# Scan phase: seeding of the down and right passes moved from the Scalar engine to the Vector engine, with one seed semaphore per pass

A Trainium2 kernel in raw Bass, reviewed for correctness before it was run.

## The reference

~~~python
import numpy as np
import jax
import jax.numpy as jnp
def _softmax(x, axis=-1):
    return jax.nn.softmax(x, axis=axis)
def _gelu(x):
    return jax.nn.gelu(x, approximate=True)
def _silu(x):
    return jax.nn.silu(x)
def _sigmoid(x):
    return jax.nn.sigmoid(x)
def _layernorm(x, axis=-1, eps=1e-5):
    m = jnp.mean(x, axis=axis, keepdims=True)
    v = jnp.var(x, axis=axis, keepdims=True)
    return (x - m) / jnp.sqrt(v + eps)
def _scatter_add(tgt, idx, src, axis=0):
    return tgt.at[idx].add(src)
def _segment_sum(src, seg, n):
    return jax.ops.segment_sum(src, seg, n)
kernel_name = 'mk_conv_preact_d2_conv_nchw48_2c24cf'
def setup_inputs(seed: int = 0):
    np.random.seed(seed)
    _w = jnp.asarray
    def _rec_inputs():
        import jax
        import jax.numpy as jnp
        _gk = jax.random.key(seed)
        x = -0.0002221 + 1 * jax.random.normal(jax.random.fold_in(_gk, 1), (2, 48, 512, 512), jnp.float32)
        return x
    x = _rec_inputs()
    def _L0_conv_setup():
        import jax, jax.numpy as jnp
        import numpy as np
        from jax import lax
        DIM = 48
        HEADS = 8
        NBLK = 4
        DN = ('NCHW', 'OIHW', 'NCHW')
        EPS = 1e-12
        def _to_blocks(t, b, heads, c, h1, w1, N):
            t = t.reshape(b, heads, c, h1, N, w1, N)
            t = t.transpose(0, 1, 2, 4, 6, 3, 5)
            return t.reshape(b, heads, c * N * N, h1 * w1)
        def _from_blocks(t, b, heads, c, h1, w1, N):
            t = t.reshape(b, heads, c, N, N, h1, w1)
            t = t.transpose(0, 1, 2, 5, 3, 6, 4)
            return t.reshape(b, heads * c, h1 * N, w1 * N)
        key = jax.random.key(seed)
        ks = jax.random.split(key, 5)
        return {'x': jax.random.normal(ks[0], (2, DIM, 512, 512), dtype=jnp.float32), 'qkv_w': jax.random.normal(ks[1], (3 * DIM, DIM, 1, 1), dtype=jnp.float32) * 0.05, 'dw_w': jax.random.normal(ks[2], (3 * DIM, 1, 3, 3), dtype=jnp.float32) * 0.05, 'proj_w': jax.random.normal(ks[3], (DIM, DIM, 1, 1), dtype=jnp.float32) * 0.05, 'temperature': jnp.ones((HEADS, 1, 1), dtype=jnp.float32)}
    _L0_conv_all = _L0_conv_setup()
    _L0_conv_in = {k: v for k, v in _L0_conv_all.items() if k in ('qkv_w', 'dw_w', 'proj_w', 'temperature', )}
    del _L0_conv_all
    def _L1_conv_setup():
        import jax, jax.numpy as jnp
        import numpy as np
        B, C, H, W = (32, 48, 64, 128)
        K = 5
        def _conv1d(x, w, b):
            y = jax.lax.conv_general_dilated(x, w, window_strides=(1,), padding=[(2, 2)], dimension_numbers=('NCH', 'OIH', 'NCH'))
            return y + b[None, :, None]
        key = jax.random.key(seed)
        ks = jax.random.split(key, 7)
        s = 0.02
        return {'x': jax.random.normal(ks[0], (B, C, H, W), dtype=jnp.float32), 'down_w': jax.random.normal(ks[1], (C, C, K), dtype=jnp.float32) * s, 'down_b': jax.random.normal(ks[2], (C,), dtype=jnp.float32) * s, 'right_w': jax.random.normal(ks[3], (C, C, K), dtype=jnp.float32) * s, 'right_b': jax.random.normal(ks[4], (C,), dtype=jnp.float32) * s, 'left_w': jax.random.normal(ks[5], (C, C, K), dtype=jnp.float32) * s, 'left_b': jax.random.normal(ks[6], (C,), dtype=jnp.float32) * s}
    _L1_conv_all = _L1_conv_setup()
    _L1_conv_in = {k: v for k, v in _L1_conv_all.items() if k in ('down_w', 'down_b', 'right_w', 'right_b', 'left_w', 'left_b', )}
    del _L1_conv_all
    return {
        "x": x,
        "L0_conv_qkv_w": _L0_conv_in["qkv_w"],
        "L0_conv_dw_w": _L0_conv_in["dw_w"],
        "L0_conv_proj_w": _L0_conv_in["proj_w"],
        "L0_conv_temperature": _L0_conv_in["temperature"],
        "L1_conv_down_w": _L1_conv_in["down_w"],
        "L1_conv_down_b": _L1_conv_in["down_b"],
        "L1_conv_right_w": _L1_conv_in["right_w"],
        "L1_conv_right_b": _L1_conv_in["right_b"],
        "L1_conv_left_w": _L1_conv_in["left_w"],
        "L1_conv_left_b": _L1_conv_in["left_b"],
    }
def reference(x, L0_conv_qkv_w, L0_conv_dw_w, L0_conv_proj_w, L0_conv_temperature, L1_conv_down_w, L1_conv_down_b, L1_conv_right_w, L1_conv_right_b, L1_conv_left_w, L1_conv_left_b):
    import jax
    import jax.numpy as jnp
    def _L0_conv_ref(x, qkv_w, dw_w, proj_w, temperature):
        import jax, jax.numpy as jnp
        import numpy as np
        from jax import lax
        DIM = 48
        HEADS = 8
        NBLK = 4
        DN = ('NCHW', 'OIHW', 'NCHW')
        EPS = 1e-12
        def _to_blocks(t, b, heads, c, h1, w1, N):
            t = t.reshape(b, heads, c, h1, N, w1, N)
            t = t.transpose(0, 1, 2, 4, 6, 3, 5)
            return t.reshape(b, heads, c * N * N, h1 * w1)
        def _from_blocks(t, b, heads, c, h1, w1, N):
            t = t.reshape(b, heads, c, N, N, h1, w1)
            t = t.transpose(0, 1, 2, 5, 3, 6, 4)
            return t.reshape(b, heads * c, h1 * N, w1 * N)
        b, _, h, w = x.shape
        N = NBLK
        h_pad = -h % N
        w_pad = -w % N
        if h_pad or w_pad:
            x = jnp.pad(x, ((0, 0), (0, 0), (0, h_pad), (0, w_pad)), mode='reflect')
        h_after, w_after = (h + h_pad, w + w_pad)
        h1, w1 = (h_after // N, w_after // N)
        qkv = lax.conv_general_dilated(x, qkv_w, (1, 1), 'VALID', dimension_numbers=DN)
        qkv = lax.conv_general_dilated(qkv, dw_w, (1, 1), ((1, 1), (1, 1)), dimension_numbers=DN, feature_group_count=3 * DIM)
        q, k, v = jnp.split(qkv, 3, axis=1)
        c = DIM // HEADS
        q = _to_blocks(q, b, HEADS, c, h1, w1, N)
        k = _to_blocks(k, b, HEADS, c, h1, w1, N)
        v = _to_blocks(v, b, HEADS, c, h1, w1, N)
        q = q / jnp.maximum(jnp.linalg.norm(q, axis=-1, keepdims=True), EPS)
        k = k / jnp.maximum(jnp.linalg.norm(k, axis=-1, keepdims=True), EPS)
        attn = jnp.einsum('bhcn,bhdn->bhcd', q, k) * temperature
        attn = jax.nn.softmax(attn, axis=-1)
        out = jnp.einsum('bhcd,bhdn->bhcn', attn, v)
        out = _from_blocks(out, b, HEADS, c, h1, w1, N)
        out = lax.conv_general_dilated(out, proj_w, (1, 1), 'VALID', dimension_numbers=DN)
        return out[:, :, :h, :w]
    def _L1_conv_ref(x, down_w, down_b, right_w, right_b, left_w, left_b):
        import jax, jax.numpy as jnp
        import numpy as np
        B, C, H, W = (32, 48, 64, 128)
        K = 5
        def _conv1d(x, w, b):
            y = jax.lax.conv_general_dilated(x, w, window_strides=(1,), padding=[(2, 2)], dimension_numbers=('NCH', 'OIH', 'NCH'))
            return y + b[None, :, None]
        Bb, Cc, Hh, Ww = x.shape
        def step(w, b):
            def f(carry, inp):
                nxt = inp + _conv1d(carry, w, b)
                return (nxt, nxt)
            return f
        xs = jnp.moveaxis(x, 2, 0)
        d0 = xs[0]
        _, d_rest = jax.lax.scan(step(down_w, down_b), d0, xs[1:])
        D = jnp.concatenate([d0[None], d_rest], 0)
        seq = jnp.concatenate([D[Hh - 3::-1], D[Hh - 1:Hh]], 0)
        u0 = D[Hh - 1]
        _, u_rest = jax.lax.scan(step(down_w, down_b), u0, seq)
        U = jnp.concatenate([u0[None], u_rest], 0)[::-1]
        ws = jnp.moveaxis(jnp.moveaxis(U, 0, 2), 3, 0)
        r0 = ws[0]
        _, r_rest = jax.lax.scan(step(right_w, right_b), r0, ws[1:])
        R = jnp.concatenate([r0[None], r_rest], 0)
        l0 = R[Ww - 1]
        _, l_rest = jax.lax.scan(step(left_w, left_b), l0, R[Ww - 2::-1])
        L = jnp.concatenate([l0[None], l_rest], 0)[::-1]
        return jnp.moveaxis(L, 0, 3)
    def _gn(v, G=16, eps=1e-5):
        B_, C_, H_, W_ = v.shape
        g = v.reshape(B_, G, C_ // G, H_, W_)
        m = jnp.mean(g, axis=(2, 3, 4), keepdims=True)
        s = jnp.var(g, axis=(2, 3, 4), keepdims=True)
        return ((g - m) / jnp.sqrt(s + eps)).reshape(v.shape)
    def _ln_c(v, eps=1e-6):
        m = jnp.mean(v, axis=1, keepdims=True)
        s = jnp.var(v, axis=1, keepdims=True)
        return (v - m) / jnp.sqrt(s + eps)
    def _ln_t(v, eps=1e-5):
        m = jnp.mean(v, axis=-1, keepdims=True)
        s = jnp.var(v, axis=-1, keepdims=True)
        return (v - m) / jnp.sqrt(s + eps)
    def _to_tokens(v):
        B_, C_, H_, W_ = v.shape
        return v.reshape(B_, C_, H_ * W_).transpose(0, 2, 1)
    def _from_tokens(t, like):
        B_, C_, H_, W_ = like.shape
        return t.transpose(0, 2, 1).reshape(B_, C_, H_, W_)
    x = x + _L0_conv_ref(_gn(x), L0_conv_qkv_w, L0_conv_dw_w, L0_conv_proj_w, L0_conv_temperature)
    x = x + _L1_conv_ref(_gn(x), L1_conv_down_w, L1_conv_down_b, L1_conv_right_w, L1_conv_right_b, L1_conv_left_w, L1_conv_left_b)
    return x
_drawn_inputs = setup_inputs
def setup_inputs(seed=0):
    import zlib
    import numpy as np
    out = dict(_drawn_inputs(seed))
    spreads = {'L0_conv_temperature': (1.0, 0.6)}
    factors = {'L0_conv_qkv_w': 8.0,
     'L0_conv_dw_w': 8.0,
     'L0_conv_proj_w': 8.0,
     'L1_conv_right_b': 4.413,
     'L1_conv_left_b': 3.663,
     'L1_conv_down_b': 3.069}
    for name, (base, spread) in spreads.items():
        noise = np.random.default_rng([zlib.crc32(name.encode()), seed]).standard_normal(out[name].shape)
        drawn = base * np.exp(spread * noise) if base else spread * noise
        out[name] = jnp.asarray(drawn.astype(out[name].dtype))
    for name, factor in factors.items():
        out[name] = (out[name] * factor).astype(out[name].dtype)
    return out
~~~

## The kernel before

This version passed the check below.

Parts that the change does not touch are left out, as marked.

~~~python
from contextlib import ExitStack
import concourse.bass as bass
from concourse import mybir
F32 = mybir.dt.float32
F32R = mybir.dt.float32r
ALU = mybir.AluOpType
ACT = mybir.ActivationFunctionType
AX = mybir.AxisListType
B, C, H, W = 2, 48, 512, 512
HEADS = 8
HC = C // HEADS
N = 4
TOK = W // N
HD = HC * N * N
ODD = 64
PP = ODD + C
T = 16
G = H // T
NP = T // 2
NB = T // N
W2 = W // 2
K = 5
GN_EPS = 1e-5
WAYS = ("down", "up", "right", "left")
GROUP = C // 16
RUN = T * W
NV = HEADS * HD // 128
# ... lines 28 to 33 left out
def program(nc, x, wqkv, dwqkv, projT, temp, down_w, down_b, right_w, right_b, left_w, left_b,
            gstat, gsel, g112, ident, order, out):
    def dram(name, shape):
        return nc.dram_tensor(name, shape, F32).ap()
# ... lines 38 to 43 left out
    with ExitStack() as whole:
        def sem(name):
            return whole.enter_context(nc.semaphore(name))
        def keep(name, shape, dt=F32):
            return whole.enter_context(nc.sbuf_tensor(name, shape, dt))
# ... lines 49 to 55 left out
        with ExitStack() as before_scan:
            def until_scan(name, shape, dt=F32):
                return before_scan.enter_context(nc.sbuf_tensor(name, shape, dt))
# ... lines 59 to 75 left out
def attention(nc, sem, x, wqkv, dwqkv, gstat, gsel, g112, ident, weights, eye, g112_sb, sumsq, ones, gram_sb,
              v_blocks, scan_high, scan_low, scan_bias, scan_params):
    HQ = 2 * HEADS
    QKV = 3 * C
    NT = NB * G
    CASTS = N + 2
    EDGE = 64
    CH, FM = 2048, 512
    SLOTS = 4
    NCH = C * H * W // 128 // CH
    PER = CH // FM
    SMALL = 2 * FM
    NSMALL = C * H * W // 128 // SMALL
    FIRST_G, LAST_G = 1, 1 + NSMALL // NB
    MEAN_G, VAR_G, ROOT_G = LAST_G + 1, LAST_G + 3, G - 2
    NPARAM = 4 + 2 * 5 + 8 + 12
    def sample(b, f):
        return x[b].rearrange("c h w -> (c h w)").rearrange("(p n f) -> p n f", p=128, f=f)
    with ExitStack() as inner:
            def sbi(name, shape, dt=F32):
                return inner.enter_context(nc.sbuf_tensor(name, shape, dt))
            def psum(name, shape):
                return inner.enter_context(nc.psum_tensor(name, shape, F32))
# ... lines 99 to 149 left out
            MAIN, EDGES = 5, 4
# ... lines 151 to 154 left out
            def vt_at(slot, dy, lo, hi):
                return vt[:, slot, :, N * dy + lo:N * dy + hi, :]
            def qk_of(ps):
                return ps[:, :, 0:2 * C].rearrange("p d (h c) -> p h d c", c=HC)
            def v_of(ps):
                return ps[:, :, 2 * C:QKV].rearrange("p d (h c) -> p h d c", c=HC)
            def phases(tile, s, r):
# ... lines 162 to 164 left out
            with nc.Block() as block:
# ... lines 166 to 180 left out
                def _(sp):
                    def rows(n, shift, top, end):
                        if top and shift < 0:
                            return slice(1, N), slice(0, N - 1)
# ... lines 185 to 189 left out
                    def load_main(b, n, s, top=False, end=False):
                        for at, ch, nch, shift in ((0, 0, 32, -1), (32, 0, 32, 0), (64, 0, 32, 1), (96, 32, 16, -1), (112, 32, 16, 0)):
                            to, frm = rows(n, shift, top, end)
                            sp.dma_start(raw[at:at + nch, s, to], x[b, ch:ch + nch, frm]).then_inc(main_in[b][s], 16)
                    def load_edge(b, n, s, end=False):
                        to, frm = rows(n, 1, False, end)
# ... lines 196 to 242 left out
                def _(act):
# ... lines 244 to 255 left out
                    def v_block(b, n, g, i):
# ... lines 257 to 259 left out
                        act.wait_ge(vt_done[b], n + 1)
                        nc.scalar.copy(v_out[:, half, :, i % 2, :], vt_ps[:, 0:NV]).then_inc(vt_moved[b], 1)
                        if i % 2:
                            act.wait_ge(vt_moved[b], n + 1)
# ... lines 264 to 271 left out
                    def take(b, n, i, dy):
                        act.wait_ge(conv_done[b], N * n + dy + 1)
                        left = bank(dy, 0, 0, 3)
                        nc.scalar.copy(qk_at(i % 2, dy, 0, 3), qk_of(left))
                        nc.scalar.copy(vt_at(i % 2, dy, 0, 3), v_of(left)).then_inc(act_moved[b], 1)
                    def group(b, g, first=False, last=False):
                        for i in range(NB):
# ... lines 279 to 317 left out
                    for n, (taps, bias) in enumerate(weights):
                        for r in range(2):
                            act.dma_start(scan_bias[ODD * r:ODD * r + C, n:n + 1], bias).then_inc(scan_params, 16)
                            for shift in range(3):
                                for q in range(2):
# ... lines 323 to 441 left out
                def _(v):
# ... lines 443 to 462 left out
                    def add_spread(b):
# ... lines 464 to 467 left out
                        link(nc.vector.tensor_tensor(diff[:], diff[:], diff[:], ALU.mult))
                        nc.vector.tensor_tensor(mv[:, 1:2], mv[:, 1:2], diff[:], ALU.add).then_inc(mv_ready, 1)
                    def row_stats(b):
                        v.wait_ge(group_mv, b + 1)
                        sel = ps_sel.rearrange("p (l two) -> p l two", two=2)
                        nc.vector.tensor_scalar(var[:], sel[:, :, 1], GN_EPS, None, ALU.add).then_inc(var_ready, 1)
                        nc.vector.tensor_copy(mean0[:, :, b], sel[:, :, 0]).then_inc(stat_taken, 1)
                        v.wait_ge(stat_taken, 2 * b + 2)
                        nc.vector.tensor_scalar(negmean0[:, :, b], mean0[:, :, b], -1.0, None, ALU.mult).then_inc(negmean_ready, 1)
                    def scaled_taps(b):
                        v.wait_ge(var_ready, b + 1)
# ... lines 479 to 509 left out
                    for s in range(SLOTS):
                        v.wait_ge(chunk_used[s], NCH // SLOTS)
                    own_means()
                    add_spread(0)
# ... lines 514 to 547 left out
                    def add_squares(b, n, first):
# ... lines 549 to 551 left out
                        sums = sumsq[:, b].rearrange("p h d -> p (h d)")
                        nc.vector.tensor_tensor(sums, sums, sq[:], ALU.add).then_inc(squared[b], 1)
                    def group(b, g, first=False, last=False, sampled=False):
                        for i in range(NB):
# ... lines 556 to 619 left out
def attention_weights_and_mix(nc, sem, sumsq, ones, gram_sb, temp, eye, order, x, projT, attT, v_blocks, x1_scan, x1_stats, x1_mv):
    HQ = 2 * HEADS
    NM = N * N // 2
    NBANK = 4
    GROUPS = B * G
    with ExitStack() as ctx:
        def sb(name, shape):
            return ctx.enter_context(nc.sbuf_tensor(name, shape, F32))
        def psum(name, shape):
            return ctx.enter_context(nc.psum_tensor(name, shape, F32))
# ... lines 630 to 667 left out
        with nc.Block() as block:
# ... lines 669 to 831 left out
            def _(act):
# ... lines 833 to 843 left out
                def turned_out(n, s, i):
                    act.wait_ge(turn_done, n + 1)
                    nc.scalar.copy(turned[:, s, :, i, :], t_ps[:]).then_inc(turn_moved, 1)
                def group(j, s, first=False, early=False):
                    for i in range(NB):
# ... lines 849 to 874 left out
            def _(v):
# ... lines 876 to 884 left out
                for b in range(B):
# ... lines 886 to 893 left out
                    nc.vector.tensor_tensor(diag[:], eye[0:HD, 0:HD].unsqueeze(1).broadcast_to([HD, HEADS, HD]),
                                            to_all(by_kind[:, b, :, 1:2]), ALU.mult).then_inc(scaled, 1)
                    link(nc.vector.tensor_tensor(att[:], gram_sb[:, b], to_all(by_kind[:, b, :, 0:1]), ALU.mult))
                    v.wait_ge(spread, b + 1)
                    halves = att[:].rearrange("p (f h) d -> p f (h d)", f=2)
                    link(nc.vector.tensor_tensor(halves, halves, o_ps[0:HD, 0:2, 0:4 * HD], ALU.mult))
                    link(nc.vector.tensor_reduce(top[:, b], att[:], AX.X, ALU.max))
                    nc.vector.tensor_scalar(top[:, b], top[:, b], -1.0, None, ALU.mult).then_inc(negmax, 1)
                    v.wait_ge(exped, HEADS * (b + 1))
                    link(nc.vector.reciprocal(total[:, b], total[:, b]))
                    nc.vector.tensor_tensor(soft[:, :, HD:2 * HD], soft[:, :, HD:2 * HD], to_all(total[:, b].unsqueeze(2)),
                                            ALU.mult).then_inc(probs, 1)
                    v.wait_ge(transposed, b + 1)
                    nc.vector.tensor_copy(attT[:, b].rearrange("p (f k) d -> p f (k d)", f=3),
                                          o_ps[:, 0:3, 0:4 * HD]).then_inc(att_ready, 1)
                def sums(b, g, s, pair):
# ... lines 910 to 912 left out
                    nc.vector.tensor_tensor(
                        scan_t[:, s, q, low:NP:2].rearrange("p i (j two) -> p i j two", two=2),
                        o_ps[0:PP, bank:bank + 2].rearrange("p two (i j) -> p i j two", j=TOK),
                        res[:, s, low:NP:2, q:W:2].rearrange("p i (j two) -> p i j two", two=2),
                        ALU.add).then_inc(summed, 1)
                def stats(b, g, s, low, last):
                    j = G * b + g
# ... lines 920 to 946 left out
def scans(nc, sem, w_hi, w_lo, b_sb, mv, g112_sb, x1_scan, d_rows, u_cols, r_cols, l_rows):
    LP = W2
    RING = 16
    LEAD = 4
    LAG = 2
    AHEAD = 2
    HIS, LOS, SLOTS = 4, 2, 4
    TAPS_OF = {"down": 0, "up": 0, "right": 1, "left": 2}
    IN = {"down": 0, "up": 1, "right": 1, "left": 0}
    LOADS = {"down": 4, "up": 2, "right": 1, "left": 1}
    STORES = {"down": 1, "up": 2, "right": 1, "left": 4}
    KEPT = {"down": (0, 0), "up": (1, 1), "right": (1, 0), "left": (1, 1)}
    FIRST_RIGHT = 1 + 2 * B
    with ExitStack() as ctx:
        def sb(name, shape, dt=F32):
            return ctx.enter_context(nc.sbuf_tensor(name, shape, dt))
        def psum(name):
            return ctx.enter_context(nc.psum_tensor(name, [PP, SLOTS, B, LP], F32))
# ... lines 965 to 968 left out
        ring = sb("ring", [PP, RING, B, LP])
        gn1_scale, gn1_bias = sb("gn1_scale", [PP, B]), sb("gn1_bias", [PP, B])
        mean, var, root = sb("gn1_mean", [PP, B]), sb("gn1_var", [PP, B]), sb("gn1_root", [PP, B])
        off, gm = sb("gn1_off", [PP, B]), sb("gn1_gm", [PP, B])
        down_shift = sb("down_shift", [PP, B])
        ps, gn_ps = psum("scan_ps"), ctx.enter_context(nc.psum_tensor("gn1_ps", [PP, 2, B], F32))
        edges_clear, between_clear = sem("edges_clear"), sem("between_clear")
        mean_ready, group_mean, var_ready, group_var = (
            sem("gn1_mean_ready"), sem("gn1_group_mean"), sem("gn1_var_ready"), sem("gn1_group_var"))
        sum_ready, root_ready, scale_ready, gn1_step = (
            sem("gn1_sum_ready"), sem("gn1_root_ready"), sem("gn1_scale_ready"), sem("gn1_step"))
        slots_set, conv_done, low_done = sem("slots_set"), sem("conv_done"), sem("low_done")
        hi_ready, state_done, lo_ready = sem("hi_ready"), sem("state_done"), sem("lo_ready")
        act_seeded, dve_seeded = sem("act_seeded"), sem("dve_seeded")
        seeded = {"down": act_seeded, "up": dve_seeded, "right": act_seeded, "left": dve_seeded}
        loaded = {way: [sem(f"{way}_loaded{s}") for s in range(2)] for way in WAYS}
        stored = {way: [sem(f"{way}_stored{s}") for s in range(2)] for way in WAYS}
        laid = {way: sem(f"{way}_laid") for way in ("up", "left")}
        skipped_in, first_right = sem("skipped_in"), sem("first_right")
        def states0(way):
            return W * WAYS.index(way)
        def convs0(way):
            return (W - 1) * WAYS.index(way)
        def seeds0(way):
            return W * (WAYS.index(way) // 2)
        def arriving(way, s):
            return lines[IN[way]][:, s if way == "down" else 1 - s]
        def leaving(way, s):
            return lines[1 - IN[way]][:, s]
        def landed(way, g, s):
            return 8 * LOADS[way] * (g - s) + 16 * LOADS[way] * (1 - KEPT[way][s])
        def line(way, s, k, kept=False):
            if way == "down":
                return arriving(way, s).rearrange("p (b t n) -> p b t n", b=B, t=T)[:, :, x1_row(k)]
            if way == "right":
                return arriving(way, s).rearrange("p (b n t) -> p b n t", b=B, t=T)[:, :, :, k]
            at = T - 1 - k
            if kept and way == "up":
                back = T * s + k
                if back == 2 * T - 1:
# ... lines 1009 to 1012 left out
        def state(way, s, k):
            if way in laid:
                return ring[:, RING - 1 - k % RING]
            return leaving(way, s).rearrange("p (t b n) -> p t b n", b=B, t=T)[:, k % T]
        def high_of(k):
            return hi[:, k % HIS, :, 1:LP + 1]
        def low_of(k):
            return lo[:, k % LOS, :, 1:LP + 1]
        def arrived(engine, way, g, s, k, kept):
            if kept and KEPT[way][s]:
                if way == "up" and s == 1 and k == T - 1:
                    engine.wait_ge(skipped_in, 16)
            elif k == 0:
                engine.wait_ge(loaded[way][s], landed(way, g, s))
        def slot_free(engine, way, g, k, kept):
            if not (way == "down" and kept and k < SLOTS):
                engine.wait_ge(lo_ready, states0(way) + T * g + k - SLOTS + 1)
        def high_free(engine, way, g, k, first):
            if not (way == "down" and first and k < HIS):
                engine.wait_ge(state_done, states0(way) + T * g + k - HIS + 1)
        def load_down(queue, g, s, q):
            for b in range(B):
                queue.dma_start(arriving("down", s)[ODD * q:ODD * q + C].rearrange("p (b x) -> p b x", b=B)[:, b],
                                x1_groups(x1_scan, b)[:, bass.ds(g, 1), q].rearrange("c g f t n -> c (g f t n)")
                                ).then_inc(loaded["down"][s], 16)
        with nc.Block() as block:
            @block.sync
            def _(sp):
                def one(t, g):
                    return t[bass.ds(g, 1)]
                def load_up(g, s, last=False):
                    rows = arriving("up", s).rearrange("p (t x) -> p t x", t=T)
                    here = one(d_rows, g * -1 + (G - 1)).rearrange("g p t b n -> (g p) t (b n)")
                    before = one(d_rows, G - 1 if last else g * -1 + (G - 2)).rearrange("g p t b n -> (g p) t (b n)")
                    sp.dma_start(rows[:, 1:T], here[:, 0:T - 1]).then_inc(loaded["up"][s], 16)
                    sp.dma_start(rows[:, 0:1], before[:, T - 1:T]).then_inc(loaded["up"][s], 16)
                def load_right(g, s):
                    sp.dma_start(arriving("right", s), one(u_cols, g).rearrange("g p b h t -> (g p) (b h t)")
                                 ).then_inc(loaded["right"][s], 16)
                def load_left(g, s):
                    sp.dma_start(arriving("left", s), one(r_cols, g * -1 + (G - 1)).rearrange("g p t b n -> (g p) (t b n)")
                                 ).then_inc(loaded["left"][s], 16)
                def consumed(way, g):
                    sp.wait_ge(seeded[way], seeds0(way) + T * g - T)
                def store_rows(way, dst, g, s):
                    sp.wait_ge(state_done, states0(way) + T * g + T)
                    sp.dma_start(one(dst, g).rearrange("g p a b c -> (g p) (a b c)"), leaving(way, s)).then_inc(stored[way][s], 16)
                def all_laid(way, g):
                    sp.wait_ge(laid[way], (T // LEAD) * g + T // LEAD)
                def store_up(g, s):
                    for b in range(B):
                        tile = leaving("up", s).rearrange("p (b c x) -> p b c x", b=B, c=W // T)[:, b]
                        sp.dma_start(u_cols[:, :, b, bass.ds(g * -NP + NP * (G - 1), NP)].rearrange("c p h t -> p c (h t)"),
                                     tile).then_inc(stored["up"][s], 16)
                def store_left(g, s):
                    all_laid("left", g)
                    for b in range(B):
                        for r in range(2):
                            tile = leaving("left", s)[ODD * r:ODD * r + C].rearrange("p (b g x) -> p b g x", b=B, g=G)[:, b]
                            sp.dma_start(l_rows[b, :, :, r, bass.ds(g * -1 + (G - 1), 1)].rearrange("c g w h t -> c g (w h t)"),
                                         tile).then_inc(stored["left"][s], 16)
                def every_store(way):
                    for s in range(2):
                        sp.wait_ge(stored[way][s], 16 * STORES[way] * (G // 2))
                def first_columns():
                    return arriving("right", 0).rearrange("p (b h t) -> p b h t", b=B, t=T)
                def hand_on(s):
                    all_laid("up", G - 2 + s)
                    rest = leaving("up", s).rearrange("p (b c h t) -> p b c h t", b=B, c=W // T, t=T)
                    for b in range(B):
                        sp.dma_start(first_columns()[:, b, NP * (1 - s):NP * (2 - s)].rearrange("p h t -> p (h t)"),
                                     rest[:, b, 0].rearrange("p h t -> p (h t)")).then_inc(first_right, 16)
                for s in range(2):
                    sp.wait_ge(between_clear, s + 1)
                    load_down(sp, s, s, 0)
                with sp.Fori(1, G // 2) as i:
                    for s in range(2):
                        consumed("down", 2 * i + s)
                        for q in range(2):
                            load_down(sp, 2 * i + s, s, q)
                        store_rows("down", d_rows, 2 * i + s - 2, s)
                for s in range(2):
                    store_rows("down", d_rows, G - 2 + s, s)
                for s in range(2):
                    sp.wait_ge(stored["down"][s], 16 * (G // 2 - 1))
                sp.dma_start(skipped[:].rearrange("p b n -> p (b n)"),
                             one(d_rows, G - 3)[:, :, T - 1].rearrange("g p b n -> (g p) (b n)")).then_inc(skipped_in, 16)
                every_store("down")
                for s in range(2):
                    consumed("up", 2 + s)
                    load_up(2 + s, s)
                    all_laid("up", s)
                    store_up(s, s)
                with sp.Fori(2, G // 2 - 1) as i:
                    for s in range(2):
                        consumed("up", 2 * i + s)
                        load_up(2 * i + s, s)
                        all_laid("up", 2 * i + s - 2)
                        store_up(2 * i + s - 2, s)
                for s in range(2):
                    consumed("up", G - 2 + s)
                    load_up(G - 2 + s, s, last=s == 1)
                    all_laid("up", G - 4 + s)
                    store_up(G - 4 + s, s)
                sp.wait_ge(seeded["up"], seeds0("up") + T * (G - 1))
                for s in range(2):
                    sp.wait_ge(stored["up"][s], 16 * STORES["up"] * (G // 2 - 1))
                sp.dma_start(first_columns()[:, :, 2 * NP:], one(u_cols, 0)[:, :, :, 2 * NP:].rearrange("g p b h t -> (g p) b h t")
                             ).then_inc(first_right, 16)
                for s in range(2):
                    hand_on(s)
                    store_up(G - 2 + s, s)
                every_store("up")
                load_right(1, 1)
                with sp.Fori(1, G // 2) as i:
                    for s in range(2):
                        consumed("right", 2 * i + s)
                        load_right(2 * i + s, s)
                        store_rows("right", r_cols, 2 * i + s - 2, s)
                for s in range(2):
                    store_rows("right", r_cols, G - 2 + s, s)
                every_store("right")
                with sp.Fori(1, G // 2) as i:
                    for s in range(2):
                        consumed("left", 2 * i + s)
                        load_left(2 * i + s, s)
                        store_left(2 * i + s - 2, s)
                for s in range(2):
                    store_left(G - 2 + s, s)
                every_store("left")
            @block.tensor
            def _(pe):
                def slot(k):
                    return ps[:, k % SLOTS]
                def high_products(way, g, k):
                    pe.wait_ge(seeded[way], seeds0(way) + T * g + k + 1)
                    pe.wait_ge(hi_ready, states0(way) + T * g + k)
                    for shift in range(3):
                        last = nc.tensor.matmul(slot(k), w_hi[:, TAPS_OF[way], shift], hi[:, (k - 1) % HIS, :, shift:shift + LP],
                                                start=False, stop=False, skip_group_check=True)
                    last.then_inc(conv_done, 1)
                def low_products(way, g, k):
                    pe.wait_ge(hi_ready, states0(way) + T * g + k + 1)
                    for shift in range(3):
                        nc.tensor.matmul(slot(k), w_lo[:, TAPS_OF[way], shift], hi[:, (k - 1) % HIS, :, shift:shift + LP],
                                         start=False, stop=False, skip_group_check=True)
                    pe.wait_ge(lo_ready, states0(way) + T * g + k)
                    for shift in range(3):
                        last = nc.tensor.matmul(slot(k), w_hi[:, TAPS_OF[way], shift], lo[:, (k - 1) % LOS, :, shift:shift + LP],
                                                start=False, stop=shift == 2, skip_group_check=True)
                    last.then_inc(low_done, 1)
                def steps(way, g, first=False, last=False):
# ... lines 1165 to 1173 left out
                pe.wait_ge(edges_clear, 1)
                for j in range(SLOTS):
                    nc.tensor.matmul(slot(j), w_hi[:, 0, 0], hi[:, 0, :, 0:LP], start=True, stop=False, skip_group_check=True
                                     ).then_inc(slots_set, 1)
                for way in WAYS:
                    steps(way, 0, first=True)
                    with pe.Fori(1, G // 2 - 1) as i:
# ... lines 1181 to 1183 left out
            def _(v):
# ... lines 1185 to 1194 left out
                link(nc.vector.tensor_tensor(off[:], mean[:], gm[:], ALU.subtract))
                link(nc.vector.tensor_tensor(off[:], off[:], off[:], ALU.mult))
                nc.vector.tensor_tensor(var[:], mv[:, :, 1], off[:], ALU.add).then_inc(var_ready, 1)
                v.wait_ge(group_var, 1)
                nc.vector.tensor_scalar(var[:], gn_ps[:, 1, 0:B], GN_EPS, None, ALU.add).then_inc(sum_ready, 1)
                v.wait_ge(root_ready, 1)
                inverse_root(nc, link, gn1_scale[:], var[:], root[:])
                link(nc.vector.scalar_tensor_tensor(gn1_bias[:], gm[:], -1.0, gn1_scale[:], ALU.mult, ALU.mult))
                nc.vector.tensor_scalar(down_shift[:], gn1_bias[:], b_sb[:, 0:1], None, ALU.add).then_inc(scale_ready, 1)
                def seed(way, g, s, k, kept=False, bare=False):
                    arrived(v, way, g, s, k % T, kept)
                    slot_free(v, way, g - s, k, kept)
                    to, of = ps[:, k % SLOTS], line(way, s, k % T, kept)
                    if bare:
                        ins = nc.vector.tensor_copy(to, of)
                    else:
                        ins = nc.vector.tensor_scalar(to, of, b_sb[:, TAPS_OF[way]:TAPS_OF[way] + 1], None, ALU.add)
                    ins.then_inc(dve_seeded, 1)
                def steps(way, g, first=False, last=False):
                    for k in range(2 * T):
                        done = states0(way) + T * g + k
                        v.wait_ge(hi_ready, done + 1)
                        if not (first and k == 0):
                            v.wait_ge(low_done, convs0(way) + T * g + k)
                        if not (way == "down" and first and k < LOS):
                            v.wait_ge(state_done, done - LOS + 1)
                        nc.vector.tensor_tensor(low_of(k), ps[:, k % SLOTS], high_of(k), ALU.subtract).then_inc(lo_ready, 1)
                        if way in laid:
                            ahead = k + AHEAD
                            if ahead < 2 * T:
                                seed(way, g + ahead // T, ahead // T, ahead, first)
                            elif not last:
                                seed(way, g + ahead // T, ahead // T - 2, ahead - 2 * T)
                for way in WAYS:
                    if way in laid:
                        v.wait_ge(state_done, states0(way))
                        for k in range(AHEAD):
                            seed(way, 0, 0, k, True, k == 0)
                    steps(way, 0, first=True)
                    with v.Fori(1, G // 2 - 1) as i:
                        steps(way, 2 * i)
                    steps(way, G - 2, last=True)
            @block.gpsimd
            def _(pool):
                def room(way, g, s, k, kept):
                    if way in laid:
                        if k % LEAD == 0 and not (kept and T * s + k < RING):
                            pool.wait_ge(laid[way], (T // LEAD) * g + k // LEAD - (RING // LEAD - 1))
                    elif k == 0:
                        if not kept:
                            pool.wait_ge(stored[way][s], 8 * STORES[way] * (g - s))
                        elif way == "right":
                            pool.wait_ge(stored["up"][s], 16 * STORES["up"] * (G // 2))
                def steps(way, g, kept=False):
                    for k in range(2 * T):
                        s = k // T
                        room(way, g + s, s, k % T, kept)
                        pool.wait_ge(hi_ready, states0(way) + T * g + k + 1)
                        pool.wait_ge(lo_ready, states0(way) + T * g + k + 1)
                        nc.gpsimd.tensor_tensor(state(way, s, k), high_of(k), low_of(k), ALU.add).then_inc(state_done, 1)
                for s in range(2):
                    nc.gpsimd.memset(arriving("down", s)[32:64], 0.0).then_inc(between_clear, 1)
                pool.wait_ge(between_clear, 2)
                for way in WAYS:
                    steps(way, 0, True)
                    with pool.Fori(1, G // 2) as i:
                        steps(way, 2 * i)
            @block.scalar
            def _(act):
                def lay(way, s, k, j):
                    b, m = (j // 4, j % 4) if way == "up" else (j // 2, j % 2)
                    at = RING - LEAD - k % RING
                    if way == "left":
                        to = leaving(way, s).rearrange("p (b n t) -> p b n t", b=B, t=T)[:, b, :, T - LEAD - k + 2 * m:T - LEAD - k + 2 * m + 2]
                        return nc.scalar.copy(to, ring[:, at + 2 * m:at + 2 * m + 2, b].rearrange("p t n -> p n t"))
                    r, q = m // 2, m % 2
                    h = (T - LEAD - k) // 2
                    tile = leaving(way, s).rearrange("p (b c h m q) -> p b h c m q", b=B, c=W // T, h=NP, q=2)
                    rows = ring[ODD * q:ODD * q + C, at + r:at + LEAD:2, b]
                    return nc.scalar.copy(tile[ODD * r:ODD * r + C, b, h:h + LEAD // 2, :, :, q],
                                          rows.rearrange("p t (c m) -> p t c m", c=W // T))
                def lay_block(way, g, s, k, at, of):
                    n_ops = 8 if way == "up" else 4
                    if at == 0 and k == 0 and not (isinstance(g, int) and g < 2):
                        act.wait_ge(stored[way][s], 8 * STORES[way] * (g - s))
                    if at == 0:
                        act.wait_ge(state_done, states0(way) + T * g + k + LEAD)
                    for j in range((n_ops * at + of - 1) // of, (n_ops * (at + 1) + of - 1) // of):
                        ins = lay(way, s, k, j)
                        if j == n_ops - 1:
                            ins.then_inc(laid[way], 1)
                def seed(way, g, s, k, kept=False, bare=False):
                    arrived(act, way, g, s, k % T, kept)
                    slot_free(act, way, g - s, k, kept)
                    to, of = ps[:, k % SLOTS], line(way, s, k % T, kept)
                    if way == "down":
                        shift = gn1_bias if bare else down_shift
                        for b in range(B):
                            ins = nc.scalar.activation(to[:, b], of[:, b], ACT.Identity, bias=shift[:, b:b + 1], scale=gn1_scale[:, b:b + 1])
                    elif bare:
                        ins = nc.scalar.copy(to, of)
                    else:
                        ins = nc.scalar.activation(to, of, ACT.Identity, bias=b_sb[:, TAPS_OF[way]:TAPS_OF[way] + 1], scale=1.0)
                    ins.then_inc(act_seeded, 1)
                def behind(way, g, k):
                    at = k - LAG - LEAD - (k - LAG) % LEAD
                    gone, s = (g + at // T, at // T) if at >= 0 else (g - 1, 1)
                    for half in range(2):
                        lay_block(way, gone, s, at % T, 2 * ((k - LAG) % LEAD) + half, 2 * LEAD)
                def steps(way, g, first=False, last=False):
                    for k in range(2 * T):
                        if first and k == 0:
                            act.wait_ge(seeded[way], seeds0(way) + 1)
                        else:
                            act.wait_ge(conv_done, convs0(way) + T * g + k)
                        high_free(act, way, g, k, first)
                        nc.scalar.copy(high_of(k), ps[:, k % SLOTS]).then_inc(hi_ready, 1)
                        if way in laid:
                            if not (first and k < LEAD + LAG):
                                behind(way, g, k)
                        else:
                            ahead = k + AHEAD
                            if ahead < 2 * T:
                                seed(way, g + ahead // T, ahead // T, ahead, first)
                            elif not last:
                                seed(way, g + ahead // T, ahead // T - 2, ahead - 2 * T)
                for s in range(2):
                    act.wait_ge(between_clear, s + 1)
                    load_down(act, s, s, 1)
                act.wait_ge(sum_ready, 1)
                nc.scalar.activation(root[:], var[:], ACT.Sqrt).then_inc(root_ready, 1)
                act.wait_ge(edges_clear, 1)
                act.wait_ge(scale_ready, 1)
                act.wait_ge(slots_set, SLOTS)
                for way in WAYS:
                    if way not in laid:
                        if way == "right":
                            act.wait_ge(first_right, 16 * FIRST_RIGHT)
                        for k in range(AHEAD):
                            seed(way, 0, 0, k, True, k == 0)
                    steps(way, 0, first=True)
                    with act.Fori(1, G // 2 - 1) as i:
                        steps(way, 2 * i)
                    steps(way, G - 2, last=True)
                    if way in laid:
                        for k in range(2 * T, 2 * T + LEAD + LAG):
                            behind(way, G - 2, k)
def final_sum(nc, sem, x1_scan, l_rows, out):
    FP = 128
    NCH = B * C * G // FP
    with ExitStack() as ctx:
        def sb(name, shape):
            return ctx.enter_context(nc.sbuf_tensor(name, shape, F32))
# ... lines 1348 to 1357 left out
        with nc.Block() as block:
# ... lines 1359 to 1383 left out
            def _(v):
                def add(j, s, first):
                    v.wait_ge(x_in[s], 8 * (j - s) + 16)
                    v.wait_ge(l_in[s], 8 * (j - s) + 16)
# ... lines 1388 to 1426 left out
def kernel(**inputs):
# ... lines 1428 to 1447 left out
    args = {k: nc.dram_tensor(k, v.shape, mybir.dt.from_np(v.dtype), kind="ExternalInput").ap() for k, v in arrays.items()}
    out = nc.dram_tensor("out", (B, C, H, W), F32, kind="ExternalOutput").ap()
# ... lines 1450 to 1453 left out
~~~

## The change

All four scan directions now have their PSUM slots seeded by the Vector engine, so the Scalar engine is left with the high-part copies and the laying-out of rows. The down pass's group-norm scale and shift become one two-operand `tensor_scalar` per sample. Each direction gets its own `seeded` semaphore starting from zero, which removes the `seeds0` offsets. The waits on `slots_set` and `first_right` move with the work.

~~~diff
--- before.py
+++ after.py
@@ -978,20 +978,17 @@
         sum_ready, root_ready, scale_ready, gn1_step = (
             sem("gn1_sum_ready"), sem("gn1_root_ready"), sem("gn1_scale_ready"), sem("gn1_step"))
         slots_set, conv_done, low_done = sem("slots_set"), sem("conv_done"), sem("low_done")
         hi_ready, state_done, lo_ready = sem("hi_ready"), sem("state_done"), sem("lo_ready")
-        act_seeded, dve_seeded = sem("act_seeded"), sem("dve_seeded")
-        seeded = {"down": act_seeded, "up": dve_seeded, "right": act_seeded, "left": dve_seeded}
+        seeded = {way: sem(f"{way}_seeded") for way in WAYS}
         loaded = {way: [sem(f"{way}_loaded{s}") for s in range(2)] for way in WAYS}
         stored = {way: [sem(f"{way}_stored{s}") for s in range(2)] for way in WAYS}
         laid = {way: sem(f"{way}_laid") for way in ("up", "left")}
         skipped_in, first_right = sem("skipped_in"), sem("first_right")
         def states0(way):
             return W * WAYS.index(way)
         def convs0(way):
             return (W - 1) * WAYS.index(way)
-        def seeds0(way):
-            return W * (WAYS.index(way) // 2)
         def arriving(way, s):
             return lines[IN[way]][:, s if way == "down" else 1 - s]
         def leaving(way, s):
             return lines[1 - IN[way]][:, s]
@@ -1052,9 +1049,9 @@
                 def load_left(g, s):
                     sp.dma_start(arriving("left", s), one(r_cols, g * -1 + (G - 1)).rearrange("g p t b n -> (g p) (t b n)")
                                  ).then_inc(loaded["left"][s], 16)
                 def consumed(way, g):
-                    sp.wait_ge(seeded[way], seeds0(way) + T * g - T)
+                    sp.wait_ge(seeded[way], T * g - T)
                 def store_rows(way, dst, g, s):
                     sp.wait_ge(state_done, states0(way) + T * g + T)
                     sp.dma_start(one(dst, g).rearrange("g p a b c -> (g p) (a b c)"), leaving(way, s)).then_inc(stored[way][s], 16)
                 def all_laid(way, g):
@@ -1113,9 +1110,9 @@
                     consumed("up", G - 2 + s)
                     load_up(G - 2 + s, s, last=s == 1)
                     all_laid("up", G - 4 + s)
                     store_up(G - 4 + s, s)
-                sp.wait_ge(seeded["up"], seeds0("up") + T * (G - 1))
+                sp.wait_ge(seeded["up"], T * (G - 1))
                 for s in range(2):
                     sp.wait_ge(stored["up"][s], 16 * STORES["up"] * (G // 2 - 1))
                 sp.dma_start(first_columns()[:, :, 2 * NP:], one(u_cols, 0)[:, :, :, 2 * NP:].rearrange("g p b h t -> (g p) b h t")
                              ).then_inc(first_right, 16)
@@ -1144,9 +1141,9 @@
             def _(pe):
                 def slot(k):
                     return ps[:, k % SLOTS]
                 def high_products(way, g, k):
-                    pe.wait_ge(seeded[way], seeds0(way) + T * g + k + 1)
+                    pe.wait_ge(seeded[way], T * g + k + 1)
                     pe.wait_ge(hi_ready, states0(way) + T * g + k)
                     for shift in range(3):
                         last = nc.tensor.matmul(slot(k), w_hi[:, TAPS_OF[way], shift], hi[:, (k - 1) % HIS, :, shift:shift + LP],
                                                 start=False, stop=False, skip_group_check=True)
@@ -1204,13 +1201,17 @@
                 def seed(way, g, s, k, kept=False, bare=False):
                     arrived(v, way, g, s, k % T, kept)
                     slot_free(v, way, g - s, k, kept)
                     to, of = ps[:, k % SLOTS], line(way, s, k % T, kept)
-                    if bare:
+                    if way == "down":
+                        shift = gn1_bias if bare else down_shift
+                        for b in range(B):
+                            ins = nc.vector.tensor_scalar(to[:, b], of[:, b], gn1_scale[:, b:b + 1], shift[:, b:b + 1], ALU.mult, ALU.add)
+                    elif bare:
                         ins = nc.vector.tensor_copy(to, of)
                     else:
                         ins = nc.vector.tensor_scalar(to, of, b_sb[:, TAPS_OF[way]:TAPS_OF[way] + 1], None, ALU.add)
-                    ins.then_inc(dve_seeded, 1)
+                    ins.then_inc(seeded[way], 1)
                 def steps(way, g, first=False, last=False):
                     for k in range(2 * T):
                         done = states0(way) + T * g + k
                         v.wait_ge(hi_ready, done + 1)
@@ -1218,19 +1219,21 @@
                             v.wait_ge(low_done, convs0(way) + T * g + k)
                         if not (way == "down" and first and k < LOS):
                             v.wait_ge(state_done, done - LOS + 1)
                         nc.vector.tensor_tensor(low_of(k), ps[:, k % SLOTS], high_of(k), ALU.subtract).then_inc(lo_ready, 1)
-                        if way in laid:
-                            ahead = k + AHEAD
-                            if ahead < 2 * T:
-                                seed(way, g + ahead // T, ahead // T, ahead, first)
-                            elif not last:
-                                seed(way, g + ahead // T, ahead // T - 2, ahead - 2 * T)
+                        ahead = k + AHEAD
+                        if ahead < 2 * T:
+                            seed(way, g + ahead // T, ahead // T, ahead, first)
+                        elif not last:
+                            seed(way, g + ahead // T, ahead // T - 2, ahead - 2 * T)
+                v.wait_ge(slots_set, SLOTS)
                 for way in WAYS:
                     if way in laid:
                         v.wait_ge(state_done, states0(way))
-                        for k in range(AHEAD):
-                            seed(way, 0, 0, k, True, k == 0)
+                    elif way == "right":
+                        v.wait_ge(first_right, 16 * FIRST_RIGHT)
+                    for k in range(AHEAD):
+                        seed(way, 0, 0, k, True, k == 0)
                     steps(way, 0, first=True)
                     with v.Fori(1, G // 2 - 1) as i:
                         steps(way, 2 * i)
                     steps(way, G - 2, last=True)
@@ -1282,57 +1285,32 @@
                     for j in range((n_ops * at + of - 1) // of, (n_ops * (at + 1) + of - 1) // of):
                         ins = lay(way, s, k, j)
                         if j == n_ops - 1:
                             ins.then_inc(laid[way], 1)
-                def seed(way, g, s, k, kept=False, bare=False):
-                    arrived(act, way, g, s, k % T, kept)
-                    slot_free(act, way, g - s, k, kept)
-                    to, of = ps[:, k % SLOTS], line(way, s, k % T, kept)
-                    if way == "down":
-                        shift = gn1_bias if bare else down_shift
-                        for b in range(B):
-                            ins = nc.scalar.activation(to[:, b], of[:, b], ACT.Identity, bias=shift[:, b:b + 1], scale=gn1_scale[:, b:b + 1])
-                    elif bare:
-                        ins = nc.scalar.copy(to, of)
-                    else:
-                        ins = nc.scalar.activation(to, of, ACT.Identity, bias=b_sb[:, TAPS_OF[way]:TAPS_OF[way] + 1], scale=1.0)
-                    ins.then_inc(act_seeded, 1)
                 def behind(way, g, k):
                     at = k - LAG - LEAD - (k - LAG) % LEAD
                     gone, s = (g + at // T, at // T) if at >= 0 else (g - 1, 1)
                     for half in range(2):
                         lay_block(way, gone, s, at % T, 2 * ((k - LAG) % LEAD) + half, 2 * LEAD)
                 def steps(way, g, first=False, last=False):
                     for k in range(2 * T):
                         if first and k == 0:
-                            act.wait_ge(seeded[way], seeds0(way) + 1)
+                            act.wait_ge(seeded[way], 1)
                         else:
                             act.wait_ge(conv_done, convs0(way) + T * g + k)
                         high_free(act, way, g, k, first)
                         nc.scalar.copy(high_of(k), ps[:, k % SLOTS]).then_inc(hi_ready, 1)
                         if way in laid:
                             if not (first and k < LEAD + LAG):
                                 behind(way, g, k)
-                        else:
-                            ahead = k + AHEAD
-                            if ahead < 2 * T:
-                                seed(way, g + ahead // T, ahead // T, ahead, first)
-                            elif not last:
-                                seed(way, g + ahead // T, ahead // T - 2, ahead - 2 * T)
                 for s in range(2):
                     act.wait_ge(between_clear, s + 1)
                     load_down(act, s, s, 1)
                 act.wait_ge(sum_ready, 1)
                 nc.scalar.activation(root[:], var[:], ACT.Sqrt).then_inc(root_ready, 1)
                 act.wait_ge(edges_clear, 1)
                 act.wait_ge(scale_ready, 1)
-                act.wait_ge(slots_set, SLOTS)
                 for way in WAYS:
-                    if way not in laid:
-                        if way == "right":
-                            act.wait_ge(first_right, 16 * FIRST_RIGHT)
-                        for k in range(AHEAD):
-                            seed(way, 0, 0, k, True, k == 0)
                     steps(way, 0, first=True)
                     with act.Fori(1, G // 2 - 1) as i:
                         steps(way, 2 * i)
                     steps(way, G - 2, last=True)
~~~

## The check

The check is the build for the chip, then a run in the instruction-level simulator with its race detector on. The run must end, and the outputs must be finite and agree with the reference within bounds. The ways it can end:

A. it passes
B. a data race: two accesses to the same memory (SBUF, PSUM or DRAM) that nothing orders, a PSUM bank conflict among them
C. a semaphore race: a wait that different increments can meet, or an increment or clear that is not ordered with a wait and can change what the wait sees
D. deadlock or hang: instructions wait on each other for ever, whether the build finds the cycle, the simulator stops, or the run times out
E. NaN or inf turns up in an output or on the way
F. wrong values: finite, but they differ from the reference by more than the check allows
G. a read of memory that was never written or still holds another tile's data, or an access out of bounds
H. the build refuses the kernel: no space, an operand or instruction that the hardware rules do not allow, or a check of the builder such as low-precision accumulation
I. the chip stops the program with an error

## The review, before the run

**Seed counts.** Per way there are 2 prologue seeds, then one after each low step except the last two. That makes 512 = T·G increments on `seeded[way]`. PE waits for `T * g + k + 1`, at most 512. `consumed` waits for `T * g - T`, which is exactly the end of group g-2, the previous holder of that line buffer. Only DVE increments these semaphores, and removing `seeds0` is consistent everywhere. Two extra semaphores are harmless.

**PSUM slots.** `ps` is four slots of 2·256 fp32, one bank each.
- A seed of k+2 follows low(k), and `slot_free` asks for `lo_ready` of k-2.
- low(k-2) itself waited for `hi_ready` and `low_done`, so the ACT read and the PE writes of that bank are over. This is the pattern `up` and `left` already used.
- The `start=True` matmuls precede the first seed through the new `v.wait_ge(slots_set, SLOTS)`, so the written-bits are set.
- ACT lost its own `slots_set` wait, but its first copy into `hi` waits for `seeded[way]` ≥ 1, which comes after it.

**Line buffers.**
- `loaded["down"][s]` must reach 64: two DMAs from SP and two from ACT, 16 each. This matches.
- `first_right` must reach 80: one large DMA and four from `hand_on`. This matches.
- ACT's `lay` writes into `lines` that DVE now reads as seeds (`up` over down's input, `left` over right's). It waits for `state_done` of the new way, which follows `lo_ready`, which DVE raises after all of the old way's seeds. Safe.

**Deadlock.** `right` seeding waits for `hand_on`, which waits for ACT's trailing `behind` calls. Those come before ACT's wait on `seeded["right"]`. No cycle.

**Operands and numerics.** `to[:, b]` and `of[:, b]` are both [112, 256]. The two pointer scalars are both fp32 [112, 1], and a VectorE fp32 write to PSUM is legal. mult-then-add may round differently from ACT's fused form, which is negligible. `bare` still selects `gn1_bias` for the first row.

**Group-norm constants: least trust.** `gn1_scale`, `gn1_bias` and `down_shift` are produced on DVE and used to be consumed on ACT behind `act.wait_ge(scale_ready, 1)`. The consumer is now DVE.
- `gn1_scale` is already needed by the linked `scalar_tensor_tensor`. `gn1_bias` is written under `link(...)`. Both appear complete.
- `down_shift` is written by `nc.vector.tensor_scalar(down_shift[:], ...).then_inc(scale_ready, 1)`, with no `link`. No `v.wait_ge(scale_ready, 1)` was added.

What lies between that write and its first read:
- `v.wait_ge(slots_set, SLOTS)`: PE raises this after `edges_clear`, and nothing visible makes it depend on `scale_ready`.
- seed(0): `loaded["down"][0]` ≥ 64. Those DMAs are issued after `between_clear`, ACT's half even before `sum_ready`. Two `tensor_scalar`s follow, reading `gn1_bias`.
- seed(1): `arrived` waits only at k = 0, and `slot_free` skips for down with k < SLOTS. It has no wait at all, and it reads `shift = down_shift`.

From seed(2) on, the path is closed. low(0) waits for `hi_ready` ≥ 1, and ACT had waited for `scale_ready` before that copy. So only the two seed(1) instructions read `down_shift` unordered.

DVE program order does not close this. The Trainium skill's VectorE page says the drain between instructions is not a data-visibility fence, and its measured case is a [P,1] value read stale as the next instruction's scalar operand. It also says one intervening DVE op removes the stale read. Two intervene here, so the numbers would probably come out right. A detector that goes by semaphores would still report the pair. The rest of the kernel orders such pairs explicitly, with `link` and self-waits such as `v.wait_ge(stat_taken, 2 * b + 2)`, which suggests the detector demands it.

Chances: A 0.14, B 0.79, C 0.01, D 0.02, E 0.01, F 0.01, G 0.01, H 0.01, I 0.00

Forecast: B

## The result

The version failed with a data race.

~~~text
RaceCondition: Single-core race (core 0)
READ(down_shift) without proper synchronization with prior op WRITE(down_shift) which is DVE instruction #7156, but this READ is only synchronized with DVE instructions through #7155.
Prior Instruction I-13260 : DVE TensorScalarPtr wait:S[gn1_step]>=9 out=[dt.float32@down_shift_set:[[2, 112], [1, 2]]] in=[dt.float32@gn1_bias_set:[[2, 112], [1, 2]], dt.float32@scan_bias_set:[[3, 112], [1, 1]]] op0=AluOpType.add reverse0=False op1=AluOpType.bypass reverse1=False apply_transpose=False is_tensor_scalar_addr=False is_scalar_tensor_tensor=False is_tensor_tensor_scan=False negate_second_output=False  update:S[gn1_scale_ready]++1
Current Instruction I-13265 : DVE TensorScalarPtr out=[dt.float32@scan_ps_set+512:[[2048, 112], [1, 256]]] in=[dt.float32@lines0_set+256:[[16384, 112], [1, 256]], dt.float32@gn1_scale_set:[[2, 112], [1, 1]], dt.float32@down_shift_set:[[2, 112], [1, 1]]] op0=AluOpType.mult reverse0=False op1=AluOpType.add reverse1=False apply_transpose=False is_tensor_scalar_addr=False is_scalar_tensor_tensor=False is_tensor_tensor_scan=False negate_second_output=False 
~~~

## The repair

A later version passed the same check. Against the failing version:

~~~diff
--- before.py
+++ after.py
@@ -1220,18 +1220,19 @@
                         if not (way == "down" and first and k < LOS):
                             v.wait_ge(state_done, done - LOS + 1)
                         nc.vector.tensor_tensor(low_of(k), ps[:, k % SLOTS], high_of(k), ALU.subtract).then_inc(lo_ready, 1)
                         ahead = k + AHEAD
                         if ahead < 2 * T:
                             seed(way, g + ahead // T, ahead // T, ahead, first)
                         elif not last:
                             seed(way, g + ahead // T, ahead // T - 2, ahead - 2 * T)
                 v.wait_ge(slots_set, SLOTS)
+                v.wait_ge(scale_ready, 1)
                 for way in WAYS:
                     if way in laid:
                         v.wait_ge(state_done, states0(way))
                     elif way == "right":
                         v.wait_ge(first_right, 16 * FIRST_RIGHT)
                     for k in range(AHEAD):
                         seed(way, 0, 0, k, True, k == 0)
                     steps(way, 0, first=True)
                     with v.Fori(1, G // 2 - 1) as i:
~~~

## Why

The fault is a same-engine read after write on `down_shift` that no semaphore orders. The writer is the last line of the group-norm block on the Vector engine:

`nc.vector.tensor_scalar(down_shift[:], gn1_bias[:], b_sb[:, 0:1], None, ALU.add).then_inc(scale_ready, 1)`

Unlike the line before it, which writes `gn1_bias`, it is not wrapped in `link(...)`. It only raises `scale_ready`. Before the change that was enough, because the reader was the Scalar engine, which waits at `act.wait_ge(scale_ready, 1)` before its first seed.

The change moved the down seeds to the Vector engine and brought `v.wait_ge(slots_set, SLOTS)` along. The matching wait on `scale_ready` stayed behind in the Scalar engine's stream, where no seed reads the constants any more.

The order of events on the Vector engine is as follows.

1. `gn1_bias` is written under `link`. The next instruction, I-13260, carries `wait:S[gn1_step]>=9` and writes `down_shift`. It is DVE instruction #7156.
2. `v.wait_ge(slots_set, SLOTS)` passes on increments from PE. PE's visible wait before them is `pe.wait_ge(edges_clear, 1)`, and the message confirms that nothing there orders #7156.
3. `seed` for k = 0 is bare, so its two `tensor_scalar`s use `gn1_bias`. That was written no later than #7155, which the `gn1_step` wait covers.
4. `seed` for k = 1 uses `down_shift`. `arrived` waits only when k is 0 for this way, and `slot_free` skips when `way == "down" and kept and k < SLOTS`. No wait is emitted.

The message shows exactly this read. I-13265 writes `scan_ps_set+512`. A slot is 2·256 = 512 elements, so this is slot 1 and sample 0, the first `tensor_scalar` of the k = 1 seed. It is "only synchronized with DVE instructions through #7155", one short of the writer.

Program order between these two Vector instructions does not count for the detector. The Trainium skill's VectorE page agrees that the drain between Vector instructions is not a data-visibility fence.

The repair adds one line, `v.wait_ge(scale_ready, 1)`, before the loop over `WAYS`. `scale_ready` has one visible increment, on the write of `down_shift`. A value of 1 therefore means the write has completed.

The wait stands after the writer in the same stream, so it cannot deadlock on it. It precedes every seed, so all later reads are covered. This is a real ordering, not a way to quieten the check. The repair contains no other changed line.

The evidence does not settle whether further reads would have been reported, because the message names a single pair. By the code, the k = 1 seed of sample 1 is equally unordered. From k = 2 on, the Vector engine has waited for `hi_ready`, and the Scalar engine raises that only after its own wait on `scale_ready`. Wrapping the `down_shift` write in `link(...)` might also serve, but `link` is left out of the listing (not run).

## On a chip

Harm on a chip is possible in principle but unlikely at this distance. The Trainium skill's VectorE page measured a [P,1] scalar operand read stale by the very next Vector instruction, and says one intervening Vector instruction removed it. By the code two `tensor_scalar`s of the first seed lie between the write and the read, but nothing shown guarantees that this always suffices, and no chip run is shown.

## The review in hindsight

The review named the cause and chose the right letter. The deciding step was to list each producer of the group-norm constants against its new consumer and find that "No `v.wait_ge(scale_ready, 1)` was added." It then looked for an accidental ordering through `slots_set`, `loaded` and `slot_free`.

It placed the fault at the seed of k = 1: "It has no wait at all, and it reads `shift = down_shift`." The reported output offset of 512 elements confirms that place.

It also kept two questions apart: the numbers would probably come out right, while a detector that goes by semaphores would still object. Its claim that later seeds are closed through `hi_ready` agrees with the code, though the run did not test it.

## What to carry to other kernels

When work moves from one engine to another, list every wait that stood before it on the old engine and decide for each whether the new engine needs it too. A producer that becomes a neighbour of its reader on the Vector engine still needs a wait or an explicit drain, since program order on the Vector engine is not a data fence. Look first at prologue trips, where conditions such as `k < SLOTS` remove the waits that order the steady state.
